# A change to a kernel

A Trainium2 kernel in raw Bass. Each change is traced through the code before it is run; then its result is given, and at the end why.

## The inputs

From the reference program:

~~~python
kernel_name = 'mk_conv_preact_d4_conv_nchw2048_r4_1588b6'
~~~

The reference program's inputs, by name, type and shape:

~~~text
x: float32 [4, 512, 16, 32]
L0_conv_gate_w: float32 [8, 512]
L0_conv_w1: float32 [8, 1024, 512]
L0_conv_w2: float32 [8, 512, 1024]
L0_conv_w3: float32 [8, 1024, 512]
L1_conv_w3: float32 [512, 1, 3]
L1_conv_w7: float32 [512, 1, 7]
L1_conv_w15: float32 [512, 1, 15]
L1_conv_w_mix: float32 [32, 96]
L2_conv_w3: float32 [512, 1, 3]
L2_conv_w7: float32 [512, 1, 7]
L2_conv_w15: float32 [512, 1, 15]
L2_conv_w_mix: float32 [32, 96]
L3_conv_w3: float32 [512, 1, 3]
L3_conv_w7: float32 [512, 1, 7]
L3_conv_w15: float32 [512, 1, 15]
L3_conv_w_mix: float32 [32, 96]
~~~

## The kernel

This version passes the check below. Parts that the changes do not touch are left out, as marked.

~~~python
import concourse.bass as bass
from concourse import mybir
from contextlib import ExitStack
from dataclasses import dataclass
P = 128
BATCH, SEQ, D, F, E = 4, 512, 512, 1024, 8
QUARTERS = SEQ // P
TILES = BATCH * QUARTERS
TOKENS = BATCH * SEQ
TOP_K = 2
KD = D // P
KF = F // P
# ... lines 13 to 15 left out
MAX_BLOCKS = (TOP_K * TOKENS + E * (P - 1)) // P
COLUMNS = MAX_BLOCKS + 3
PARTS_OF_WEIGHT = 2
# ... lines 19 to 30 left out
LAGS = (sum(SCALES) + 8 * len(SCALES)) * HD
# ... lines 32 to 55 left out
def head_windows(h):
    return sum(n for _, _, n in head_parts(h)) + 1
# ... lines 58 to 71 left out
def last_use(l, i):
    j, pair = PIECES[i]
    return max(n for n, (layer, h, part) in enumerate(TASKS)
               if layer == l and same_batches(part, pair) and any(group == j for _, group in head_units(h)))
# ... lines 76 to 79 left out
for _i, (_l, _h) in enumerate(HEAD_SEQUENCE):
# ... lines 81 to 83 left out
    RING_AFTER.append(max((_n + 1 for _n, (_layer, _head, _) in enumerate(TASKS) if (_layer, _head) in _old), default=None))
# ... lines 85 to 93 left out
def slot_free(l, i):
    tile, pair = SHARES[i]
    first = l * LAYER_TASKS + next(n for n, (h, part) in enumerate(LAYER_ORDER) if head_tile(h) == tile and same_batches(part, pair))
    return max((n + 1 for n, (_, h, part) in enumerate(TASKS[:first])
# ... lines 98 to 113 left out
STORES = ((9, 11, 16, range(BATCH)), (13, 6, 11, range(BATCH)), (19, 0, 6, range(PAIR)),
          (19, 0, 3, range(PAIR, BATCH)), (22, 3, 6, range(PAIR, BATCH)))
def build(nc, x, gate_wT, w13T, w2T, taps, mixT, out):
# ... lines 117 to 120 left out
    with ExitStack() as ctx:
# ... lines 122 to 125 left out
        ident = sb("ident", [P, P])
# ... lines 127 to 129 left out
        to_row = sb("to_row", [P, 1 + COLUMNS], i32)
        put = sb("put", [P, 1], i32)
        row_value = sb("row_value", [P, 1 + COLUMNS])
        table = sb("table", [1, E + PAIR], i32)
        lasting = Lasting(ident, group_mean, whole, y_row, to_row, put, row_value, table, sem("filters_out"), sem("up_done"),
# ... lines 135 to 139 left out
class Lasting:
    ident: object
# ... lines 142 to 161 left out
def experts_part(nc, block, lasting_ctx, x, gate_wT, w13T, w2T, acc, taps, mixT, filters, lasting):
    f32, f32r, i32, u32 = mybir.dt.float32, mybir.dt.float32r, mybir.dt.int32, mybir.dt.uint32
    ALU, ACT, AX = mybir.AluOpType, mybir.ActivationFunctionType, mybir.AxisListType
    ident, group_mean, y_row, to_row, put, row_value, table = (
        lasting.ident, lasting.group_mean, lasting.y_row, lasting.to_row, lasting.put, lasting.row_value, lasting.table)
    filters_out, up_done, down_done, w13_ok, w2_ok, added, sp_passed = (
        lasting.filters_out, lasting.up_done, lasting.down_done, lasting.w13_ok, lasting.w2_ok, lasting.added, lasting.sp_passed)
    x_rows = x.rearrange("b (p q) h w -> b p q (h w)", q=QUARTERS)
    normal = nc.dram_tensor("normal", [TOKENS, D], f32).ap()
    normal_rows = normal.rearrange("(b p q) n -> b p q n", b=BATCH, q=QUARTERS)
    with ExitStack() as ctx:
        def sb(name, shape, dt=f32):
            return ctx.enter_context(nc.sbuf_tensor(name, shape, dt))
        def ps(name, shape):
            return ctx.enter_context(nc.psum_tensor(name, shape, f32))
        def sem(name):
            return lasting_ctx.enter_context(nc.semaphore(name))
        front = sb("front", [P, 2 * KD * 2 * F + KD * P], f32r)
        w13_hi, w13_lo = (front[:, n * KD * 2 * F:(n + 1) * KD * 2 * F].rearrange("p (k t n) -> p k t n", k=KD, t=2) for n in range(2))
        xT_hi = front[:, 2 * KD * 2 * F:].rearrange("p (k n) -> p k n", k=KD)
        rows = sb("rows", [P, TILES, D])
        w13_raw = sb("w13_raw", [P, KD, 2, F])
        w2_raw = sb("w2_raw", [P, KF, D])
        w2_hi = sb("w2_hi", [P, KF, D], f32r)
        w2_lo = sb("w2_lo", [P, KF, D], f32r)
        hT_hi = sb("hT_hi", [P, KF, P], f32r)
        hT_lo = sb("hT_lo", [P, KF, P], f32r)
        xT_lo = sb("xT_lo", [P, KD, P], f32r)
        block_row = sb("block_row", [P, D])
        logits_T = block_row[0:E, :]
        silu = sb("silu", [P, F])
        hidden = sb("hidden", [P, F])
        from_row = sb("from_row", [P, COLUMNS], i32)
        fetch = sb("fetch", [P, 1], i32)
        gate_sb = sb("gate_sb", [P, KD, E])
        early_w2 = w2_raw[:, :, :].rearrange("p k n -> p (k n)")
        late_rows = rows[:, :, :].rearrange("p i n -> p (i n)")
        filter_sb = late_rows[:, 0:4 * LAGS].rearrange("p (i s n) -> p i s n", i=2, s=2)
        taps_sb = late_rows[:, 4 * LAGS:4 * LAGS + CHUNKS * sum(SCALES)].rearrange("p (c k) -> p c k", c=CHUNKS)
        mix_at = 4 * LAGS + CHUNKS * sum(SCALES)
        mix_sb = late_rows[:, mix_at:mix_at + CHUNKS * 3 * HD].rearrange("p (c s d) -> p c s d", c=CHUNKS, s=3)
        gate_xT = early_w2.rearrange("p (s k n) -> p s k n", s=2, k=KD)
# ... lines 204 to 210 stand in the diff
        pad_row = y_row[:, :]
        row_id = sb("row_id", [P, COLUMNS])
        no_row = sb("no_row", [P, COLUMNS])
        bn = sb("bn", [P, BATCH, QUARTERS, 6])
        mv = sb("mv", [P, BATCH, 2])
        gmv = sb("gmv", [P, BATCH, 2])
        dev = sb("dev", [P, BATCH, 2])
        rstd = sb("rstd", [P, BATCH, 4])
        ids = sb("ids", [P, TILES])
        pad_id = sb("pad_id", [P, 1])
        rev = sb("rev", [P, E])
        thresholds = sb("thresholds", [P, TILES])
        eq, score, pick1, pick2, lg2, mask, slot = (
            hidden[:, n * P:(n + 1) * P].rearrange("p (i e) -> p i e", e=E) for n in range(7))
        both_picks, both_slots = (hidden[:, n * P:(n + 2) * P].rearrange("p (j i e) -> p j i e", j=TOP_K, e=E) for n in (2, 0))
        restart, totals, running = (
            silu[:, n * P:(n + 1) * P].rearrange("p (e i) -> p e i", i=TILES) for n in range(3))
        from_here, ones, slot_row = (silu[:, n * P:(n + 1) * P] for n in range(3, 6))
        best = silu[:, 6 * P:7 * P].rearrange("p (n i) -> p n i", n=8)
        over = silu[:, 7 * P:8 * P].rearrange("p (e n) -> p e n", e=E)
        nblocks = sb("nblocks", [P, 4, E])
        slot_id = sb("slot_id", [P, TOP_K, TILES], i32)
        slot_low = sb("slot_low", [P, TOP_K, TILES])
        slot_base = sb("slot_base", [P, TOP_K, TILES])
        block_row_at = sb("block_row_at", [P, COLUMNS])
        pick_weight = sb("pick_weight", [P, TOP_K, TILES])
        pair_end_ok = lasting.pair_end_ok
        pair_over = sb("pair_over", [1, PAIR, TILES])
        pair_end = sb("pair_end", [1, PAIR])
        xT_ps = ps("xT_ps", [P, 512])
        gate_ps = ps("gate_ps", [P, 2, 512])
        up_ps = ps("up_ps", [P, 2, 512])
        hT_ps = ps("hT_ps", [P, KF, P])
        y_ps = ps("y_ps", [P, 512])
        def logits_bank(b):
            return up_ps[:, 0, :] if b == BATCH - 1 else y_ps
        gate_banks = [gate_ps[:, n, :] for n in range(2)] + [
            hT_ps[:, n * 4:n * 4 + 4, :].rearrange("p k n -> p (k n)") for n in range(2)]
        x_in = [sem(f"x_in{b}") for b in range(BATCH)]
# ... lines 250 to 263 left out
        logits = sem("logits")
# ... lines 265 to 268 left out
        table_ready = sem("table_ready")
        place_ok = sem("place_ok")
        id_block_ok = sem("id_block_ok")
        weight_block_ok = sem("weight_block_ok")
# ... lines 273 to 277 left out
        normal_out = sem("normal_out")
        w13_in = [sem(f"w13_in{k}") for k in range(KD)]
# ... lines 280 to 282 left out
        row_in = sem("row_in")
        xT_done = sem("xT_done")
# ... lines 285 to 292 left out
        values_ok = sem("values_ok")
        y_free = sem("y_free")
        passed = sem("passed")
        taps_in = sem("taps_in")
        filter_zero = sem("filter_zero")
        product_ok = sem("product_ok")
        filter_hi_ok = sem("filter_hi_ok")
        filter_ok = sem("filter_ok")
        def by_group(q):
            return filters[q, :, q * HD:q * HD + CHUNKS * P // HD * 2 * LAGS].rearrange("r (a n) -> r a n", n=2 * LAGS)
        def load_w13(eng, e, k):
            eng.dma_start(w13_raw[:, k], w13T[bass.ds(e, 1), k].rearrange("o p t n -> (o p) t n"))\
               .then_inc(w13_in[k], 16)
        def load_w2(eng, e, half):
            k = slice(half * KF // 2, (half + 1) * KF // 2)
            eng.dma_start(w2_raw[:, k], w2T[bass.ds(e, 1), :, k].rearrange("o p t n -> (o p) t n"))\
               .then_inc(w2_in[half], 16)
        def all_blocks(eng, new_expert, body, after_first):
            def one_expert(e, first):
                if not isinstance(e, int):
                    new_expert(e, first)
                body(e, first, True)
                after_first(e, first)
                last = last_block_of(eng, table, e)
                with eng.If(last > first):
                    with eng.Fori(first + 1, last + 1) as g:
                        body(e, g, False)
            one_expert(0, 0)
            with eng.Fori(1, E) as e:
                one_expert(e, last_block_of(eng, table, e - 1) + 1)
        @block.sync
        def _(sp):
            for b in range(BATCH):
                sp.dma_start(rows[:, b * QUARTERS:(b + 1) * QUARTERS, 0:D], x_rows[b]).then_inc(x_in[b], 16)
            for k in range(KD):
                load_w13(sp, 0, k)
            for b in range(BATCH):
                sp.wait_ge(normed, b + 1)
                sp.dma_start(normal_rows[b], rows[:, b * QUARTERS:(b + 1) * QUARTERS, 0:D]).then_inc(normal_out, 16)
            sp.wait_ge(normal_out, 16 * BATCH)
# ... lines 333 to 342 stand in the diff
                    if k >= 2:
                        sp.wait_ge(w13_in[k - 2], 16 * (e + 1))
                    load_w13(sp, e, k)
                for half in range(2):
                    sp.wait_ge(w2_ok, (e - 1) * 2 + half + 1)
                    sp.wait_ge(w13_in[KD - 2 + half], 16 * (e + 1))
                    load_w2(sp, e, half)
                for i in range(2):
                    wait_apart(sp, filter_ok, e * 2 + (i - 1), sp_passed)
                    for q in range(QUARTERS):
                        sp.dma_start(by_group(q)[:, bass.ds(e * 8 + (4 * i - 8), P // HD)],
                                     filter_sb[:, i].rearrange("p s n -> p (s n)")).then_inc(filters_out, 16)
        @block.gpsimd
        def _(pool):
            steps = [0]
            def step(ins):
                steps[0] += 1
                ins.then_inc(pool_step, 1)
                pool.wait_ge(pool_step, steps[0])
            step(nc.gpsimd.memset(ident[:, :], 0.0))
            step(nc.gpsimd.affine_select(out=ident[:, :], in_=ident[:, :], compare_op=ALU.not_equal, fill=1.0,
                                         base=0, pattern=[[-1, P]], channel_multiplier=1))
            nc.gpsimd.memset(lasting.whole[:, :], 1.0 / GROUP_SIZE).then_inc(consts, 1)
            step(nc.gpsimd.memset(group_mean[:, :], 1.0 / GROUP_LANES))
            blocks = group_mean[:, :].rearrange("p (a c) -> p a c", c=GROUP_LANES)
            step(nc.gpsimd.affine_select(out=blocks, in_=blocks, compare_op=ALU.is_ge, fill=0.0, base=0,
                                         pattern=[[-GROUP_LANES, P // GROUP_LANES], [0, GROUP_LANES]],
                                         channel_multiplier=1))
            step(nc.gpsimd.affine_select(out=blocks, in_=blocks, compare_op=ALU.is_ge, fill=0.0,
                                         base=GROUP_LANES - 1,
                                         pattern=[[GROUP_LANES, P // GROUP_LANES], [0, GROUP_LANES]],
                                         channel_multiplier=-1))
            nc.gpsimd.memset(ones, 1.0).then_inc(consts, 1)
            step(nc.gpsimd.memset(from_here, 1.0))
            step(nc.gpsimd.affine_select(out=from_here, in_=from_here, compare_op=ALU.is_ge, fill=0.0,
                                         base=0, pattern=[[-1, P]], channel_multiplier=1))
            step(nc.gpsimd.memset(pad_row, 0.0))
            step(nc.gpsimd.iota(pad_id[:, :], pattern=[[0, 1]], base=TOKENS + 1, channel_multiplier=1,
                                allow_small_or_imprecise_dtypes=True))
            step(nc.gpsimd.iota(ids[:, :].rearrange("p (b q) -> p b q", q=QUARTERS),
                                pattern=[[SEQ, BATCH], [1, QUARTERS]], base=1, channel_multiplier=QUARTERS,
                                allow_small_or_imprecise_dtypes=True))
            step(nc.gpsimd.iota(block_row_at[:, :], pattern=[[P, COLUMNS]], base=0, channel_multiplier=0,
                                allow_small_or_imprecise_dtypes=True))
            step(nc.gpsimd.iota(rev[:, :], pattern=[[-1, E]], base=E, channel_multiplier=0,
                                allow_small_or_imprecise_dtypes=True))
            step(nc.gpsimd.iota(thresholds[:, :], pattern=[[P, TILES]], base=0, channel_multiplier=0,
                                allow_small_or_imprecise_dtypes=True))
            step(nc.gpsimd.memset(thresholds[:, 0:1], -1.0))
            step(nc.gpsimd.iota(slot_row, pattern=[[1, P]], base=0, channel_multiplier=0,
                                allow_small_or_imprecise_dtypes=True))
            step(nc.gpsimd.memset(restart[:, :, :], 1.0))
            nc.gpsimd.memset(restart[:, :, 0:1], 0.0).then_inc(consts, 1)
            def gather(row):
                pool.indirect_dma_start(
                    out=block_row[:, :], out_offset=None, in_=normal,
                    in_offset=bass.IndirectOffsetOnAxis(row.bitcast(u32), 0)).then_inc(row_in, 16)
            def fetch_rows(g):
                at = slice(g, g + 1) if isinstance(g, int) else bass.ds(g, 1)
                nc.gpsimd.tensor_copy(fetch[:, :], from_row[:, at]).then_inc(fetch_ok, 1)
                wait_apart(pool, fetch_ok, g, passed)
                gather(fetch[:, 0:1])
            def add_block(g):
                pool.wait_ge(acc_ready, 16)
                wait_apart(pool, added, 16 * (g + 1), y_free)
                nc.gpsimd.tensor_copy(put[:, :], to_row[:, bass.ds(g + 1, 1)]).then_inc(put_ok, 1)
                wait_apart(pool, put_ok, g + 1, passed)
                wait_apart(pool, y_ok, g + 1 + FREE, passed)
                pool.indirect_dma_start(
# ... lines 412 to 419 stand in the diff
            fetch_rows(1)
            pool.wait_ge(row_in, 32)
# ... lines 422 to 427 stand in the diff
                pool.wait_ge(xT_done, g + 1)
                fetch_rows(g + 1)
                with pool.If(g > 1):
                    add_block(g - 2)
            all_blocks(pool, lambda e, g: None, body, lambda e, g: None)
            g = last_block_of(pool, table, E - 1)
            add_block(g - 1)
            add_block(g)
            pool.wait_ge(added, 16 * (g + 2))
            pool.wait_ge(row_in, 16 * (g + 2))
        @block.scalar
        def _(act):
            act.sem_inc(y_ok, FREE)
            act.dma_start(gate_sb[:, :, :], gate_wT).then_inc(gate_in, 16)
            def root(b):
                act.wait_ge(rooted, 2 * b + 1)
                nc.scalar.activation(rstd[:, b, 1:2], rstd[:, b, 0:1], ACT.Sqrt).then_inc(rooted, 1)
            def copy_gate_xT(b):
                if b >= 2:
                    act.wait_ge(gate_done, b - 1)
                for k in range(KD):
                    act.wait_ge(gxT_ps, KD * b + k + 1)
                    nc.scalar.activation(gate_xT[:, b % 2, k, :], gate_banks[k], ACT.Copy).then_inc(gxT_sb, 1)
            def copy_logits_T(b):
                act.wait_ge(gate_done, b + 1)
                if b:
                    act.wait_ge(logits, b)
                nc.scalar.activation(logits_T, xT_ps[0:E, :], ACT.Copy).then_inc(logits_T_ok, 1)
            for b in range(BATCH):
                root(b)
                if b:
                    copy_logits_T(b - 1)
                copy_gate_xT(b)
            copy_logits_T(BATCH - 1)
            def split_w13(e, g0, chunks=range(KD)):
                for k in chunks:
                    act.wait_ge(w13_in[k], 16 * (e + 1))
                    if not isinstance(e, int):
                        act.wait_ge(up_done, g0 * KD + (k + 1 - KD))
                    nc.scalar.activation(w13_hi[:, k], w13_raw[:, k], ACT.Copy).then_inc(w13_hi_ok, 1)
# ... lines 468 to 470 left out
            def split_w2(e, g0):
                if not isinstance(e, int):
                    act.wait_ge(down_done, g0 + FREE)
                for half in range(2):
                    act.wait_ge(w2_in[half], 16 * (e + 1))
                    k = slice(half * KF // 2, (half + 1) * KF // 2)
                    nc.scalar.activation(w2_hi[:, k], w2_raw[:, k], ACT.Copy).then_inc(w2_hi_ok, 1)
            def after_first(e, g0):
                split_w2(e, g0)
                if not isinstance(e, int):
                    for i in range(2):
                        act.wait_ge(product_ok, e * 2 + (i - 1))
                        nc.scalar.activation(filter_sb[:, i, 0].bitcast(f32r), filter_sb[:, i, 1], ACT.Copy).then_inc(filter_hi_ok, 1)
            def xT_high(g):
                act.wait_ge(xT_done, g + 1)
# ... lines 486 to 495 left out
            def body(e, g, first):
# ... lines 497 to 503 left out
                nc.scalar.activation(silu[:, :].rearrange("p (a n) -> p a n", a=2), gate_ps[:, :, :], ACT.Silu).then_inc(silu_ok, 1)
# ... lines 505 to 508 left out
            act.wait_ge(table_ready, 1)
# ... lines 510 to 516 left out
        def _(dve):
# ... lines 518 to 547 left out
            for b in range(BATCH):
# ... lines 549 to 559 left out
                step(nc.vector.tensor_tensor(onehot[:, t], score[:, t, :], best[:, which, t, None].to_broadcast(bc), ALU.is_equal))
            for first_batch, end_batch in ((0, BATCH - 1), (BATCH - 1, BATCH)):
                dve.wait_ge(logits, end_batch)
                t = slice(first_batch * QUARTERS, end_batch * QUARTERS)
                lg = logits_bank(first_batch)[:, 0:TILES * E].rearrange("p (i e) -> p i e", e=E)
                pick(lg, 0, 6, pick1, t)
                step(nc.vector.scalar_tensor_tensor(lg2[:, t, :], pick1[:, t, :], LOW, lg[:, t], ALU.mult, ALU.add))
                pick(lg2, 1, 7, pick2, t)
                nc.vector.tensor_tensor(mask[:, t, :], pick1[:, t, :], pick2[:, t, :], ALU.add).then_inc(mask_ready, 1)
            nc.vector.tensor_tensor(best[:, 2, :], best[:, 1, :], best[:, 0, :], ALU.subtract).then_inc(gap_ready, 1)
            def weigh_picks():
                dve.wait_ge(exped, 1)
                step(nc.vector.tensor_scalar(best[:, 4, :], best[:, 3, :], 1.0, None, ALU.add))
                step(nc.vector.reciprocal(best[:, 5, :], best[:, 4, :]))
                step(nc.vector.tensor_tensor(pick_weight[:, 1, :], best[:, 3, :], best[:, 5, :], ALU.mult))
                step(nc.vector.tensor_copy(pick_weight[:, 0, :], best[:, 5, :]))
                step(nc.vector.tensor_copy(weight_part[:, 0], pick_weight[:, :, :]))
                count(nc.vector.tensor_tensor(weight_part[:, 1], pick_weight[:, :, :], weight_part[:, 0].bitcast(f32), ALU.subtract))
            dve.wait_ge(ranks, 2)
            step(nc.vector.tensor_copy(totals[:, :, :], hT_ps[:, 4, :].rearrange("p (i e) -> p e i", e=E)))
            step(nc.vector.tensor_tensor_scan(running[:, :, :].rearrange("p e i -> p (e i)"),
                                              restart[:, :, :].rearrange("p e i -> p (e i)"),
                                              totals[:, :, :].rearrange("p e i -> p (e i)"), 0.0, ALU.mult, ALU.add))
            step(nc.vector.tensor_tensor(over[:, :, :], running[:, :, TILES - 1:TILES].to_broadcast([P, E, TILES]),
                                         thresholds[:, None, :].to_broadcast([P, E, TILES]), ALU.is_gt))
            step(nc.vector.tensor_reduce(nblocks[:, 0, :], over[:, :, :], axis=AX.X, op=ALU.add))
            step(nc.vector.tensor_tensor_scan(nblocks[:, 1, :], ones[:, 0:E], nblocks[:, 0, :], 0.0, ALU.mult, ALU.add))
            step(nc.vector.tensor_tensor(nblocks[:, 2, :], nblocks[:, 1, :], nblocks[:, 0, :], ALU.subtract))
            nc.vector.tensor_scalar(table[0:1, 0:E], nblocks[0:1, 1, :], 1.0, None, ALU.subtract).then_inc(table_ready, 1)
            for b in range(PAIR):
                end = (b + 1) * QUARTERS
                count(nc.vector.tensor_scalar(pair_over[0:1, b, :], thresholds[0:1, :], running[0:1, E - 1, end - 1:end], None, ALU.is_lt))
            step(nc.vector.tensor_scalar(nblocks[:, 3, :], nblocks[:, 2, :], float(P), None, ALU.mult))
            step(nc.vector.tensor_tensor(running[:, :, :], running[:, :, :], nblocks[:, 3, :, None].to_broadcast([P, E, TILES]), ALU.add))
            step(nc.vector.tensor_tensor(slot[:, :, :], running[:, :, :].rearrange("p e i -> p i e"),
                                         hT_ps[:, 0, :].rearrange("p (i e) -> p i e", e=E), ALU.subtract))
            step(nc.vector.tensor_tensor(both_slots, slot[:, None, :, :].to_broadcast([P, TOP_K, TILES, E]), both_picks, ALU.mult))
            step(nc.vector.tensor_reduce(best[:, 6:8, :], both_slots, axis=AX.X, op=ALU.add))
            step(nc.vector.tensor_copy(slot_id[:, :, :], best[:, 6:8, :]))
            step(nc.vector.tensor_scalar(slot_id[:, :, :], slot_id[:, :, :], P - 1, None, ALU.bitwise_and))
# ... lines 600 to 605 stand in the diff
                nc.vector.tensor_tensor(place[:, j], slot_row[:, None, :].to_broadcast([P, TILES, P]),
                                        slot_low[:, j, :, None].to_broadcast([P, TILES, P]), ALU.is_equal).then_inc(place_ok, 1)
                flush()
                nc.vector.tensor_tensor(id_block[:, j], at_block[:, j], ids[:, :, None].to_broadcast(wide),
                                        ALU.mult).then_inc(id_block_ok, 1)
            def expand_weights():
                flush()
                for j in range(TOP_K):
                    for v in range(PARTS_OF_WEIGHT):
                        nc.vector.tensor_tensor(weight_block[:, j, :, v, :], at_block[:, j],
                                                weight_part[:, v, j, :, None].bitcast(f32).to_broadcast(wide),
                                                ALU.mult).then_inc(weight_block_ok, 1)
            def take_ids():
                dve.wait_ge(ids_done, 1)
                step(nc.vector.tensor_copy(row_id[:, :], hT_ps[:, 1, 0:COLUMNS]))
                step(nc.vector.tensor_scalar(from_row[:, :], row_id[:, :], -1.0, 0.0, ALU.add, ALU.max))
                dve.sem_inc(route_ok, 1)
            def take_targets():
                step(nc.vector.tensor_scalar(no_row[:, :], row_id[:, :], 0.0, None, ALU.is_equal))
                step(nc.vector.tensor_scalar(no_row[:, :], no_row[:, :], pad_id[:, :], None, ALU.mult))
                count(nc.vector.scalar_tensor_tensor(to_row[:, 1:1 + COLUMNS], row_id[:, :], -1.0, no_row[:, :], ALU.add, ALU.add))
            def take_pair_end():
                step(nc.vector.tensor_reduce(pair_end[0:1, :], pair_over[0:1, :, :], axis=AX.X, op=ALU.add))
                step(nc.vector.tensor_scalar(pair_end[0:1, :], pair_end[0:1, :], nblocks[0:1, 2, E - 1:E], None, ALU.add))
                nc.vector.tensor_scalar(table[0:1, E:E + PAIR], pair_end[0:1, :], 1.0, 16.0, ALU.add, ALU.mult).then_inc(pair_end_ok, 1)
            def take_weights():
                dve.wait_ge(values_done, 1)
                step(nc.vector.tensor_copy(row_value[:, 1:1 + COLUMNS], y_ps[:, 0:COLUMNS]))
                nc.vector.tensor_tensor(row_value[:, 1:1 + COLUMNS], row_value[:, 1:1 + COLUMNS],
                                        y_ps[:, COLUMNS:2 * COLUMNS], ALU.add).then_inc(values_ok, 1)
            def split_w13(e, g0, chunks=range(KD)):
                for k in chunks:
                    dve.wait_ge(w13_hi_ok, KD * e + (k + 1))
                    nc.vector.tensor_tensor(w13_lo[:, k], w13_raw[:, k], w13_hi[:, k].bitcast(f32),
                                            ALU.subtract).then_inc(w13_ok, 1)
            def split_w2(e, g0):
                for half in range(2):
                    dve.wait_ge(w2_hi_ok, 2 * e + (half + 1))
                    k = slice(half * KF // 2, (half + 1) * KF // 2)
                    nc.vector.tensor_tensor(w2_lo[:, k], w2_raw[:, k], w2_hi[:, k].bitcast(f32),
                                            ALU.subtract).then_inc(w2_ok, 1)
            def after_first(e, g0):
                if isinstance(e, int):
                    split_w2(e, g0)
                    dve.wait_ge(taps_in, 32)
                    dve.wait_ge(filter_zero, 1)
                    return
                dve.wait_ge(filters_out, e * 128 + (FILTERS_FREE - 128))
                for i in range(2):
                    c = bass.ds(e * 2 + (i - 2), 1)
                    tap = 0
                    for s, k in enumerate(SCALES):
                        at = SCALE_AT[s] + (QUARTERS - 1) * HD
                        last = nc.vector.tensor_tensor(
                            filter_sb[:, i, 1, at:at + k * HD].rearrange("p (k d) -> p k d", d=HD),
                            taps_sb[:, c, tap:tap + k].rearrange("p o k -> p (o k)")[:, :, None].to_broadcast([P, k, HD]),
                            mix_sb[:, c, s, :].to_broadcast([P, k, HD]), ALU.mult)
                        tap += k
                    last.then_inc(product_ok, 1)
                split_w2(e, g0)
                for i in range(2):
                    dve.wait_ge(filter_hi_ok, e * 2 + (i - 1))
                    nc.vector.tensor_tensor(filter_sb[:, i, 1].bitcast(f32r), filter_sb[:, i, 1], filter_sb[:, i, 0],
                                            ALU.subtract).then_inc(filter_ok, 1)
            def xT_low(g):
                dve.wait_ge(xT_hi_ok, g + 1)
                nc.vector.tensor_tensor(xT_lo[:, :, :].rearrange("p a n -> p (a n)"), xT_ps[:, :],
                                        xT_hi[:, :, :].rearrange("p a n -> p (a n)").bitcast(f32), ALU.subtract).then_inc(xT_ok, 1)
            def hT_low(g):
                dve.wait_ge(hT_hi_ok, g + 1)
                nc.vector.tensor_tensor(hT_lo[:, :, :], hT_ps[:, :, :], hT_hi[:, :, :].bitcast(f32),
                                        ALU.subtract).then_inc(hT_ok, 1)
            def body(e, g, first):
                if not isinstance(g, int):
                    hT_low(g - 1)
                dve.wait_ge(silu_ok, g + 1)
                if not isinstance(g, int):
                    dve.wait_ge(hT_done, g)
                nc.vector.tensor_tensor(hidden[:, :].rearrange("p (a n) -> p a n", a=2),
                                        silu[:, :].rearrange("p (a n) -> p a n", a=2), up_ps[:, :, :],
                                        ALU.mult).then_inc(hidden_ok, 1)
                xT_low(g + 1)
                if isinstance(g, int):
                    take_weights()
            take_ids()
            take_targets()
            weigh_picks()
            split_w13(0, 0, [0])
            xT_low(0)
            split_w13(0, 0, [1, 2, 3])
            expand_weights()
            take_pair_end()
            all_blocks(dve, split_w13, body, after_first)
            hT_low(last_block_of(dve, table, E - 1))
        @block.tensor
        def _(pe):
            pe.sem_inc(down_done, FREE)
            pe.wait_ge(pool_step, 5)
            def group_means(b):
                pe.wait_ge(averaged, b + 1)
                nc.tensor.matmul(up_ps[:, 0, 2 * b:2 * b + 2], group_mean[:, :], mv[:, b, :], start=True, stop=True).then_inc(stat_ps, 1)
            def group_deviation(b):
                pe.wait_ge(centred, b + 1)
                nc.tensor.matmul(up_ps[:, 1, b:b + 1], group_mean[:, :], dev[:, b, 1:2], start=True, stop=True).then_inc(stat_ps, 1)
            def transpose_batch(b):
                pe.wait_ge(normed, b + 1)
                for k in range(KD):
                    if b:
                        pe.wait_ge(gxT_sb, KD * (b - 1) + k + 1)
                    for q in range(QUARTERS):
                        last = nc.tensor.transpose(gate_banks[k][:, q * P:(q + 1) * P],
                                                   rows[:, b * QUARTERS + q, k * P:(k + 1) * P], ident[:, :])
                    last.then_inc(gxT_ps, 1)
            def gate_product(b, chunks):
                if b and 0 in chunks:
                    pe.wait_ge(logits_T_ok, b)
                for k in chunks:
                    pe.wait_ge(gxT_sb, KD * b + k + 1)
                    last = nc.tensor.matmul(xT_ps[0:E, :], gate_sb[:, k, :], gate_xT[:, b % 2, k, :],
                                            start=(k == 0), stop=(k == KD - 1))
                if KD - 1 in chunks:
                    last.then_inc(gate_done, 1)
            def transpose_logits(b):
                pe.wait_ge(logits_T_ok, b + 1)
                for q in range(QUARTERS):
                    i = b * QUARTERS + q
                    last = nc.tensor.transpose(logits_bank(b)[:, i * E:(i + 1) * E], logits_T[:, q * P:(q + 1) * P], ident[0:E, 0:E])
                last.then_inc(logits, 1)
            group_means(0)
            group_deviation(0)
            pe.wait_ge(gate_in, 16)
            for b in range(BATCH):
                transpose_batch(b)
                if b:
                    transpose_logits(b - 1)
                gate_product(b, [0])
                if b + 1 < BATCH:
                    group_means(b + 1)
                gate_product(b, [1])
                if b + 1 < BATCH:
# ... lines 746 to 760 stand in the diff
                for i in range(TILES):
                    last = nc.tensor.matmul(hT_ps[:, 1, 0:COLUMNS], place[:, j, i, :], id_block[:, j, i, :],
                                            start=(j == 0 and i == 0), stop=(j == TOP_K - 1 and i == TILES - 1))
                return last
            def find_weights(j):
                pe.wait_ge(weight_block_ok, PARTS_OF_WEIGHT * (j + 1))
                for i in range(TILES):
                    last = nc.tensor.matmul(y_ps[:, 0:PARTS_OF_WEIGHT * COLUMNS], place[:, j, i, :],
                                            weight_block[:, j, i].rearrange("p v c -> p (v c)"),
                                            start=(j == 0 and i == 0), stop=(j == TOP_K - 1 and i == TILES - 1))
                return last
            def next_rows(g):
                pe.wait_ge(row_in, 16 * (g + 1))
                for k in range(KD):
                    last = nc.tensor.transpose(xT_ps[:, k * P:(k + 1) * P], block_row[:, k * P:(k + 1) * P], ident[:, :])
                last.then_inc(xT_done, 1)
            def down(g, w2_count):
                pe.wait_ge(y_ok, g + FREE)
                pe.wait_ge(w2_ok, w2_count)
                pe.wait_ge(hT_hi_ok, g + 1)
                for k in range(KF):
                    for b in (w2_hi, w2_lo):
                        nc.tensor.matmul(y_ps[:, :], hT_hi[:, k, :], b[:, k, :], start=(k == 0 and b is w2_hi), stop=False)
                pe.wait_ge(hT_ok, g + 1)
                for k in range(KF):
                    last = nc.tensor.matmul(y_ps[:, :], hT_lo[:, k, :], w2_hi[:, k, :], start=False, stop=(k == KF - 1))
                last.then_inc(down_done, 1)
            def body(e, g, first):
                pe.wait_ge(xT_ok, g + 1)
                for k in range(KD):
                    pe.wait_ge(w13_ok, KD * e + (k + 1))
                    for a, b in ((xT_hi, w13_hi), (xT_hi, w13_lo), (xT_lo, w13_hi)):
                        for t, o in ((0, gate_ps), (1, up_ps)):
                            for n in range(2):
                                last = nc.tensor.matmul(o[:, n, :], a[:, k, :], b[:, k, t, n * 512:(n + 1) * 512],
                                                        start=(k == 0 and a is xT_hi and b is w13_hi),
                                                        stop=(k == KD - 1 and a is xT_lo))
                    last.then_inc(up_done, 1)
                next_rows(g + 1)
                if isinstance(g, int):
                    find_weights(0)
                    find_weights(1).then_inc(values_done, 1)
                else:
                    down(g - 1, 2 * e if first else 2 * e + 2)
                pe.wait_ge(hidden_ok, g + 1)
# ... lines 806 to 816 stand in the diff
def conv_part(nc, block, lasting_ctx, acc, out, filters, lasting):
    f32, f32r = mybir.dt.float32, mybir.dt.float32r
    ALU, ACT, AX = mybir.AluOpType, mybir.ActivationFunctionType, mybir.AxisListType
    ident, group_mean, whole, filters_out, table = lasting.ident, lasting.group_mean, lasting.whole, lasting.filters_out, lasting.table
    acc_rows = acc[0:TOKENS, :].rearrange("(b p q) n -> b p q n", p=P, q=QUARTERS)
    out_rows = out.rearrange("b (p q) h w -> b p q (h w)", q=QUARTERS)
    phase_rows = filters.rearrange("q r n -> (q r) n")
    begin = (QUARTERS - 1) * HD
    filter_rows = phase_rows[:, begin:begin + CHUNKS * P // HD * 2 * LAGS].rearrange("p (j n) -> p j n", n=LAGS)
    with ExitStack() as ctx:
        def sb(name, shape, dt=f32):
            return ctx.enter_context(nc.sbuf_tensor(name, shape, dt))
        def ps(name, shape):
            return ctx.enter_context(nc.psum_tensor(name, shape, f32))
        def sem(name):
            return lasting_ctx.enter_context(nc.semaphore(name))
        split = sb("split", [P, GROUPS, 2, BATCH, LEAD + P], f32r)
        stream = sb("stream", [P, GROUPS, COLS])
        rowed = sb("rowed", [P, BATCH, QUARTERS, D])
        ring = sb("ring", [P, RING * 2 * P], f32r)
        shared = sb("shared", [P, SLOTS, 2, BATCH, LEAD + P], f32r)
        scaled = [sb(f"scaled{i}", [P, COLS]) for i in range(SCALED)]
        squares = rowed[:, 0:PAIR].rearrange("p b q n -> p (b q) n")[:, 0:SQUARES]
        partial = [sb(f"partial{i}", [P, 2, SPANS]) for i in range(2)]
        mean = sb("mean_c", [P, SPANS])
        msq = sb("msq_c", [P, SPANS])
        var = sb("var_c", [P, SPANS])
        std = sb("std_c", [P, SPANS])
        rstd = sb("rstd_c", [P, SPANS])
        bn = sb("bn_c", [P, PAIR, QUARTERS, 6])
        lane = sb("lane", [P, PAIR, 2])
        lane_group = sb("lane_group", [P, BATCH, 2])
        lane_dev = sb("lane_dev", [P, PAIR])
        lane_dev2 = sb("lane_dev2", [P, PAIR])
        lane_var = sb("lane_var", [P, PAIR])
        lane_std = sb("lane_std", [P, PAIR])
        lane_rstd = sb("lane_rstd", [P, BATCH])
        stat_ps = ps("stat_ps", [P, 2, 2, SPANS])
        turn_ps = [ps(f"turn_ps{i}", [P, COLS]) for i in range(2)]
        head_ps = [ps(f"head_ps{i}", [P, COLS]) for i in range(BANKS)]
        rows_in = [sem(f"rows_in{b}") for b in range(BATCH)]
# ... lines 858 to 885 left out
        def batches(pair):
            return range(BATCH) if pair is None else range(PAIR * pair, PAIR * (pair + 1))
# ... lines 888 to 898 left out
        def _(sp):
            def load_rows(b):
                sp.dma_start(rowed[:, b], acc_rows[b]).then_inc(rows_in[b], 16)
            def load_filters(i):
                l, h = HEAD_SEQUENCE[i]
                if RING_AFTER[i] is not None:
                    sp.wait_ge(head_done, RING_AFTER[i])
                for s, j0, n, taken, count in head_runs(h):
                    at, width = (RING_PLACE[h] + taken) * 2 * P, count * P
                    sp.dma_start(ring[:, at:at + 2 * n * width].bitcast(f32).rearrange("p (a n) -> p a n", n=width),
                                 filter_rows[:, 2 * (l * GROUPS + j0):2 * (l * GROUPS + j0 + n), SCALE_AT[s]:SCALE_AT[s] + width]).then_inc(ring_in[h], 16)
                at = (RING_PLACE[h] + head_windows(h) - 1) * 2 * P
                for half, m in zip((1, 0), head_shared(h)):
                    s, j, count = head_parts(h)[m]
                    begin = SCALE_AT[s] + count * P
                    sp.dma_start(ring[half * P // 2:(half + 1) * P // 2, at:at + 2 * P].bitcast(f32).rearrange("p (a n) -> p a n", n=P),
                                 filter_rows[P // 2:P, 2 * (l * GROUPS + j):2 * (l * GROUPS + j + 1), begin:begin + P]).then_inc(ring_in[h], 16)
            sp.wait_ge(filters_out, FILTERS_FREE + 16 * QUARTERS * CHUNKS)
            sp.wait_ge(lasting.w2_ok, 2 * E)
            load_filters(0)
            sp.wait_ge(lasting.w13_ok, KD * E)
            sp.wait_ge(lasting.pair_end_ok, 1)
            for b in range(PAIR):
                wait_apart(sp, lasting.added, sp.value_load(table[0:1, E + b:E + b + 1], min_val=16, max_val=16 * (MAX_BLOCKS + 1)), lasting.sp_passed)
                load_rows(b)
            last = last_block_of(sp, table, E - 1)
            wait_apart(sp, lasting.down_done, last + 1 + FREE, lasting.sp_passed)
            sp.wait_ge(rows_in[PAIR - 1], 16)
            load_filters(1)
            wait_apart(sp, lasting.added, 16 * (last + 2), lasting.sp_passed)
# ... lines 929 to 933 left out
            for tasks, first, end, bs in STORES:
                sp.wait_ge(placed, tasks)
                for b in bs:
                    sp.dma_start(out_rows[b, :, :, first * HD:end * HD], rowed[:, b, :, first * HD:end * HD]).then_inc(stored, 16)
                    stores += 1
            sp.wait_ge(stored, 16 * stores)
        @block.gpsimd
        def _(pool):
            def share(l, i):
# ... lines 943 to 949 left out
                for half, j in ((1, 2 * tile), (0, 2 * tile + 1)):
                    nc.gpsimd.tensor_copy(shared[half * P // 2:(half + 1) * P // 2, slot, :, bs.start:bs.stop, LEAD:LEAD + P],
# ... lines 952 to 956 left out
        def _(act):
# ... lines 958 to 1022 left out
        def _(dve):
# ... lines 1024 to 1190 left out
        def _(pe):
# ... lines 1192 to 1198 left out
            def spread_lanes(pair):
                pe.wait_ge(lane_step, LANE_STEPS * (pair + 1))
                for b in batches(pair):
                    at = slice(b * P // SPAN, (b + 1) * P // SPAN)
                    ins = nc.tensor.matmul(stat_ps[:, 0, 1, at], lane_rstd[:, b:b + 1].to_broadcast([P, P]), ident[:, 0:P:SPAN], start=True, stop=True)
                ins.then_inc(spread, 1)
            def turn(i):
# ... lines 1206 to 1208 left out
                pe.wait_ge(first_ok, BATCH if pair is None else PAIR * (pair + 1))
                for b in batches(pair):
                    last = nc.tensor.transpose(turn_ps[i % 2][:, b * P:(b + 1) * P], stream[:, j, b * P:(b + 1) * P], ident[:, :])
                last.then_inc(turned, 1)
            def unturn(n):
# ... lines 1214 to 1218 left out
                for b in batches(pair):
                    last = nc.tensor.transpose(turn_ps[k % 2][:, b * P:(b + 1) * P], stream[:, h, b * P:(b + 1) * P], ident[:, :])
# ... lines 1221 to 1309 left out
_OUT = (BATCH, SEQ, 16, 32)
# ... lines 1311 to 1337 left out
~~~

## The check

Each version is built for the chip and then run in the instruction-level simulator with its race detector on. The run must end, and the outputs must be finite and agree with the reference within bounds. A version can fail by a data race, a semaphore race, a deadlock, NaN or inf, wrong values, a read of memory that it has not written, or a refusal by the build. The simulator fills memory that was never written with NaN and refuses most reads of bytes that still belong to an earlier tile.

## Change 1, to the kernel above

~~~diff
--- before.py
+++ after.py
@@ -204,7 +204,7 @@
         place = w2_hi[:, :, :].rearrange("p k n -> p (k n)").rearrange("p (j i s) -> p j i s", j=TOP_K, s=P)
         id_block = w2_lo[:, :, :].rearrange("p k n -> p (k n)")[:, 0:TOP_K * TILES * COLUMNS].rearrange(
             "p (j i c) -> p j i c", j=TOP_K, i=TILES)
-        at_block = early_w2[:, 0:TOP_K * TILES * COLUMNS].rearrange("p (j i c) -> p j i c", j=TOP_K, i=TILES)
+        at_block = late_rows[:, 0:TOP_K * TILES * COLUMNS].rearrange("p (j i c) -> p j i c", j=TOP_K, i=TILES)
         weight_block = w2_lo[:, :, :].rearrange("p k n -> p (k n)")[:, TOP_K * TILES * COLUMNS:(1 + PARTS_OF_WEIGHT) * TOP_K * TILES * COLUMNS].rearrange(
             "p (j i v c) -> p j i v c", j=TOP_K, i=TILES, v=PARTS_OF_WEIGHT)
         weight_part = sb("weight_part", [P, PARTS_OF_WEIGHT, TOP_K, TILES], f32r)
@@ -333,10 +333,9 @@
             sp.wait_ge(logits, BATCH)
             sp.dma_start(taps_sb, taps).then_inc(taps_in, 16)
             sp.dma_start(mix_sb, mixT).then_inc(taps_in, 16)
-            load_w2(sp, 0, 1)
+            for half in range(2):
+                load_w2(sp, 0, half)
             sp.wait_ge(row_in, 16)
-            sp.wait_ge(weight_block_ok, PARTS_OF_WEIGHT * TOP_K)
-            load_w2(sp, 0, 0)
             with sp.Fori(1, E) as e:
                 for k in range(KD):
                     sp.wait_ge(w13_ok, (e - 1) * KD + k + 1)
@@ -412,8 +411,6 @@
                     out=acc[:, :], out_offset=bass.IndirectOffsetOnAxis(put[:, 0:1].bitcast(u32), 0),
                     in_=y_row[:, :], in_offset=None, compute_op=ALU.add).then_inc(added, 16)
             pool.wait_ge(normal_out, 16 * BATCH)
-            pool.wait_ge(logits, BATCH)
-            nc.gpsimd.memset(filter_sb, 0.0).then_inc(filter_zero, 1)
             pool.wait_ge(route_ok, 1)
             gather(from_row[:, 0:1])
             pool.wait_ge(xT_done, 1)
@@ -422,6 +419,8 @@
             pool.dma_start(acc[0:TOKENS, :].rearrange("(p a) n -> p (a n)", p=P),
                            x.rearrange("b (p a) h w -> (b p) (a h w)", a=TOKENS // P)).then_inc(acc_ready, 16)
             pool.dma_start(acc[TOKENS:TOKENS + P, :], pad_row).then_inc(added, 16)
+            pool.wait_ge(weight_block_ok, PARTS_OF_WEIGHT * TOP_K)
+            nc.gpsimd.memset(filter_sb, 0.0).then_inc(filter_zero, 1)
             def body(e, g, first):
                 if isinstance(g, int):
                     return
@@ -600,6 +599,7 @@
             step(nc.vector.tensor_copy(slot_low[:, :, :], slot_id[:, :, :]))
             step(nc.vector.tensor_tensor(slot_base[:, :, :], best[:, 6:8, :], slot_low[:, :, :], ALU.subtract))
             wide = [P, TILES, COLUMNS]
+            dve.wait_ge(normal_out, 16 * BATCH)
             for j in range(TOP_K):
                 count(nc.vector.tensor_tensor(at_block[:, j], block_row_at[:, None, :].to_broadcast(wide),
                                               slot_base[:, j, :, None].to_broadcast(wide), ALU.is_equal))
@@ -746,15 +746,16 @@
                     group_deviation(b + 1)
                 gate_product(b, range(2, KD))
             transpose_logits(BATCH - 1)
+            def keep_clock(n):
+                pe.wait_ge(w13_in[0], 16)
+                for _ in range(n):
+                    nc.tensor.matmul(gate_ps[:, 0, :], ident[:, :], w13_raw[:, 0, 0, 0:512], start=True, stop=True)
+            keep_clock(3)
             pe.wait_ge(mask_ready, 2)
             pe.wait_ge(consts, 2)
             pe.wait_ge(pool_step, 7)
             nc.tensor.matmul(hT_ps[:, 0, :], from_here, mask[:, :, :].rearrange("p i e -> p (i e)"), start=True, stop=True).then_inc(ranks, 1)
             nc.tensor.matmul(hT_ps[:, 4, :], ones, mask[:, :, :].rearrange("p i e -> p (i e)"), start=True, stop=True).then_inc(ranks, 1)
-            def keep_clock(n):
-                pe.wait_ge(w13_in[0], 16)
-                for _ in range(n):
-                    nc.tensor.matmul(gate_ps[:, 0, :], ident[:, :], w13_raw[:, 0, 0, 0:512], start=True, stop=True)
             def find_rows(j):
                 pe.wait_ge(place_ok, j + 1)
                 pe.wait_ge(id_block_ok, j + 1)
@@ -806,11 +807,12 @@
                 for k in range(KF):
                     last = nc.tensor.transpose(hT_ps[:, k, :], hidden[:, k * P:(k + 1) * P], ident[:, :])
                 last.then_inc(hT_done, 1)
-            pe.wait_ge(table_ready, 1)
-            keep_clock(9)
+            keep_clock(8)
             find_rows(0)
+            keep_clock(2)
             find_rows(1).then_inc(ids_done, 1)
             keep_clock(4)
+            pe.wait_ge(table_ready, 1)
             next_rows(0)
             all_blocks(pe, lambda e, g: None, body, lambda e, g: None)
             down(last_block_of(pe, table, E - 1), 2 * E)
~~~

### Trace

1. Hunks in order.
- Hunk 1: `at_block` moves from `early_w2` (`w2_raw`) to `late_rows` (`rows`).
- Hunk 2 (SP): both halves of w2 for expert 0 load after `logits`. `wait_ge(weight_block_ok, 4)` is removed; `row_in` 16 stays before the expert loop.
- Hunks 3 and 4 (Pool): the `filter_sb` memset moves from after `logits` to after `weight_block_ok` 4, and the Pool wait on `logits` goes.
- Hunk 5 (DVE): a wait on `normal_out` 64 before `at_block` is written.
- Hunk 6 (PE): `keep_clock` is defined earlier and run 3 times before `mask_ready`.
- Hunk 7 (PE): `keep_clock(9)` becomes 8, two more run between the `find_rows` calls, and the `table_ready` wait moves after `keep_clock(4)`.

2. Size of `at_block`. MAX_BLOCKS = (4096 + 8*127)//128 = 39 and COLUMNS = 42, so `at_block` is 2*16*42 = 1344 floats. `rows` holds 16*512 = 8192. LAGS is at least 24*HD; with three scales and HD = 32 (16 heads over D = 512), 4*LAGS exceeds 3072. So `at_block` lies inside `filter_sb` and below `taps_sb` and `mix_sb`. The taps DMAs do not touch it.

3. Does DVE overwrite normalised rows still in use? The stores that read them end with `normal_out` 64, which DVE now awaits. PE's reads are the `transpose_batch` instructions, and DVE has passed `dve.wait_ge(ranks, 2)`, raised by later PE matmuls. Matmuls complete in program order, so those reads are done.

4. Does the memset clobber `at_block`? Its last readers are the four `weight_block` products, each raising `weight_block_ok`. The `id_block` products are earlier on DVE's strict FIFO. Pool waits for 4 before `memset(filter_sb, 0.0)`. DVE's expert-1 products follow `dve.wait_ge(filter_zero, 1)`. This closes.

5. Can Pool's new wait deadlock? DVE reaches `expand_weights` after `xT_low(0)`, which needs `xT_hi_ok` 1, `xT_done` 1 and `row_in` 16. Pool issued that gather before the new wait, and also `fetch_rows(1)`, which PE's `next_rows(1)` needs. No printed line on this path needs the memset first, so there is no cycle.

6. Pool's removed `logits` wait also stood before `gather(from_row[:, 0:1])`, which writes `block_row`, an alias of `logits_T`. PE reads `logits_T` in `transpose_logits(3)`. The gather follows `route_ok`, which follows `ids_done`, raised by PE after that transpose. The order survives transitively.

7. w2 half 0 now lands in floats 0:2048 of `w2_raw`, where `gate_xT` was. Its last reader is `gate_product(3)`, which precedes the transposes that bring `logits` to 4. `at_block` is no longer there. Each half has its own semaphore. The printed lines close this.

8. `keep_clock(3)` writes `gate_ps[:, 0, :]`, which is `gate_banks[0]`. ACT's last copy from it raised `gxT_sb` to 13, and `gate_product(3, [0])` waited for that. The two extra runs between `find_rows` calls use the `gate_ps` bank, while the open group is in `hT_ps[:, 1]`. `find_rows(0)` waits `place_ok` 1, after DVE's `slot` read of that bank. No bank conflict.

9. The `table_ready` move: PE reads `table` only in `all_blocks`, still after the wait.

10. The SP wait that was removed needs its other effects listed. After `row_in` 16, SP enters the loop with e = 1, k = 0: `sp.wait_ge(w13_ok, (e - 1) * KD + k + 1)` is a wait for 1, there is no `w13_in` wait for k < 2, and then `load_w13(sp, 1, 0)` writes `w13_raw[:, 0]`. Who reads those bytes? ACT and DVE in the split of chunk 0, and also PE: `keep_clock` reads `w13_raw[:, 0, 0, 0:512]`. Is the last group, `keep_clock(4)`, ordered before the reload?

11. Before the change: `weight_block_ok` 4 follows `expand_weights`, which follows `xT_low(0)`, which waits on `xT_hi_ok` 1. ACT's `xT_high(0)` waits on `xT_done` 1, from `next_rows(0)`, which PE issues after `keep_clock(4)`. That wait ordered the reads before the reload.

12. After the change, two waits remain.
- `row_in` 16 comes from Pool's gather, after `route_ok`, after `ids_done`. That increment is on the last matmul of `find_rows(1)`, before `keep_clock(4)`, so it says nothing about those four matmuls.
- `w13_ok` 1 comes from DVE's `split_w13(0, 0, [0])`, issued before `xT_low(0)`. It needs `w13_hi_ok` 1 from ACT, whose `split_w13` for an int expert waits only on `w13_in[0]`.

13. Could ACT place its chunk-0 split after `xT_high(0)`, which would restore the order? ACT's call sites are in left-out lines. DVE's printed order is `split_w13(0, 0, [0])`, then `xT_low(0)`, then chunks 1 to 3, which matches an early ACT split but does not prove it. No other printed line leads from `keep_clock(4)` to SP.

14. In time: after `ids_done`, PE starts four 512-column fp32 matmuls, while DVE, Pool and a gather of about 2 µs run before SP may issue. The reads may finish first in practice, but no semaphore says so. The earlier `keep_clock` groups precede `ids_done` and are safe.

15. Forecast: the moved `at_block`, the riskiest new alias, is closed by the `normal_out` and `weight_block_ok` waits. The fault expected first is the write of `w13_raw[:, 0]` by expert 1's load against the PE reads in `keep_clock(4)`. The removed `weight_block_ok` wait was the only printed order between them. The race detector should report a data race; the remaining doubt is ACT's unseen order.

Verdict before the run: it fails with a data race (chance of passing: 24 in 100).

### Result

The version failed with a data race.

~~~text
RaceCondition: Single-core race (core 0)
WRITE(w13_raw) without proper synchronization with prior op READ(w13_raw) which is PE instruction #155, but this WRITE is only synchronized with PE instructions through #151. The current op is SDMA packets on HWDGE queue of SP (qSPDynamicHW) engines 0,1,2,3,4,5,6,7,8,9,10,11,12,13,14,15 (#16 on engine 0).
Prior Instruction I-1464 :  PE Matmult out=[dt.float32@gate_ps_set:[[1024, 128], [1, 512]]] in=[dt.float32@w13_raw_set:[[8192, 128], [1, 512]], dt.float32@ident_set:[[128, 128], [1, 128]]] start_tensor_calc=True stop_tensor_calc=True tile_size=(128, 128) tile_position=(0, 0) 
Current Instruction I-90 :  SP DMACopy out=[dt.float32@w13_raw_set:[[8192, 128], [1, 2048]], R64[SP_bcreg0_lo:SP_bcreg0_hi]] in=[dt.float32@in_w13T_set:R[SP_tmp_88][[2048, 128], [1, 2048]], R64[SP_bcreg0_lo:SP_bcreg0_hi]] queue=qSPDynamicHW mode=Copy oob_is_err=True cce_op=AluOpType.bypass single_packet=False ant_dge_precooked=True  update:S[w13_in0]+=16
Prior Instruction Traceback:
  File
~~~

## Trying a fix

Step 12 found it: PE is ordered only through #151, `find_rows(1)`; read #155 is the fourth matmul of `keep_clock(4)`, and I-90 is `load_w13` on `w13_raw`. SP needs a later PE increment; `xT_done` 1 is the first, without waiting for `expand_weights`.

~~~diff
--- before.py
+++ after.py
@@ -337,4 +337,5 @@
                 load_w2(sp, 0, half)
             sp.wait_ge(row_in, 16)
+            sp.wait_ge(xT_done, 1)
             with sp.Fori(1, E) as e:
                 for k in range(KD):
~~~

`xT_done` 1 rides on the last transpose of `next_rows(0)`, after `keep_clock(4)`, and PE completes in order, so all four reads precede the reload. Later increments of `xT_done` come from PE in order, hence no semaphore race. That transpose needs the gather and `table_ready`, neither of which needs SP's expert loop, so no cycle appears. Some doubt remains over the moved `at_block` and memset, whose neighbours are partly left out. Chance of passing: 88 in 100.

The patched version passed the check.

The pass confirms that `xT_done` 1 covers the reads; the patched version was not run on a chip. The patch cures the fault and keeps the change, at the cost of holding the first expert-1 load until `next_rows(0)` ends. `row_in` 16 before it is now redundant. An increment on the last matmul of `keep_clock(4)` would be a tighter place. No hunk was tested alone.

## Why change 1 failed

The rule, from the code and the message: a DMA write needs an order (here a semaphore chain) after the last earlier read of its bytes on each engine that reads them. Before the change, `weight_block_ok` 4 gave it. The Trainium skill page on TensorE says matmuls complete in program order. The overlap could occur on a chip too (not run), but `gate_ps[:, 0, :]` is then never read before the body's first matmul overwrites it with `start=True`; outputs would be unharmed.

The trace in hindsight. The trace's forecast was right, by the right cause. Steps 10 to 12 decided it, and the patched version passed with the order they found missing.

Step 9 is false in "PE reads `table` only in `all_blocks`": `down(last_block_of(pe, table, E - 1), 2 * E)` reads it too. That read is also after the moved wait, so the conclusion holds. Step 7 is loose: floats 0:2048 of `w2_raw` are slot 0 of `gate_xT`, last read by `gate_product(2, ...)`, while `gate_product(3, ...)` reads slot 1. Both precede the last `logits` increment, so its conclusion holds too.

Step 13 left ACT's order open because its call sites are left out. The message settles it: no unseen ACT order covered the reads. Step 2's HD and scale count rested on left-out constants. Step 14's timing is a guess that no run shows.

To carry over. When a wait before a DMA reload is removed, list every reader of the reloaded bytes, dummy matmuls included, and check for each reading engine that a remaining wait, directly or through a chain of waits, follows the completion of its last read or of a later instruction that completes after that read.
